# A change to a kernel

A Trainium2 kernel in raw Bass. Each change is traced through the code before it is run; then its result is given, and at the end why.

## The inputs

From the reference program:

~~~python
kernel_name = 'mk_pixart_seq_d2_seqx_r4_45ae61'
~~~

The reference program's inputs, by name, type and shape:

~~~text
x: float32 [64, 128, 256]
ctx_768: float32 [64, 128, 192]
cond_1024: float32 [64, 256]
L0_xcond_ln1_w: float32 [256]
L0_xcond_ln1_b: float32 [256]
L0_xcond_ln2_w: float32 [256]
L0_xcond_ln2_b: float32 [256]
L0_xcond_ln3_w: float32 [256]
L0_xcond_ln3_b: float32 [256]
L0_xcond_Wqkv: float32 [256, 768]
L0_xcond_bqkv: float32 [768]
L0_xcond_Wos: float32 [256, 256]
L0_xcond_bos: float32 [256]
L0_xcond_Wq: float32 [256, 256]
L0_xcond_bq: float32 [256]
L0_xcond_Wk: float32 [192, 256]
L0_xcond_bk: float32 [256]
L0_xcond_Wv: float32 [192, 256]
L0_xcond_bv: float32 [256]
L0_xcond_Woc: float32 [256, 256]
L0_xcond_boc: float32 [256]
L0_xcond_W1: float32 [256, 1024]
L0_xcond_b1: float32 [1024]
L0_xcond_W2: float32 [1024, 256]
L0_xcond_b2: float32 [256]
L0_xcond_Wmod: float32 [256, 1536]
L0_xcond_bmod: float32 [1536]
L1_xcond_ln1_w: float32 [256]
L1_xcond_ln1_b: float32 [256]
L1_xcond_g1_w: float32 [256, 256]
L1_xcond_g1_b: float32 [256]
L1_xcond_b1_w: float32 [256, 256]
L1_xcond_b1_b: float32 [256]
L1_xcond_ln2_w: float32 [256]
L1_xcond_ln2_b: float32 [256]
L1_xcond_g2_w: float32 [256, 256]
L1_xcond_g2_b: float32 [256]
L1_xcond_b2_w: float32 [256, 256]
L1_xcond_b2_b: float32 [256]
L1_xcond_sa_wq: float32 [256, 1024]
L1_xcond_sa_wkv: float32 [256, 2048]
L1_xcond_sa_wo: float32 [1024, 256]
L1_xcond_sa_bo: float32 [256]
L1_xcond_ca_lnc_w: float32 [192]
L1_xcond_ca_lnc_b: float32 [192]
L1_xcond_ca_wq: float32 [256, 1024]
L1_xcond_ca_wkv: float32 [192, 2048]
L1_xcond_ca_wo: float32 [1024, 256]
L1_xcond_ca_bo: float32 [256]
L1_xcond_ff_w1: float32 [256, 1024]
L1_xcond_ff_b1: float32 [1024]
L1_xcond_ff_w2: float32 [1024, 256]
L1_xcond_ff_b2: float32 [256]
~~~

## The kernel

This version passes the check below. Parts that the changes do not touch are left out, as marked.

~~~python
import concourse.bass as bass
from concourse import mybir
from concourse.alu_op_type import AluOpType as ALU
from collections import defaultdict, namedtuple
from contextlib import ExitStack
F = mybir.dt.float32
R = mybir.dt.float32r
ACT = mybir.ActivationFunctionType
AX = mybir.AxisListType.X
NB, T, D, CD, CH = 64, 128, 256, 192, 96
G = 4
NG = NB // G
NX = 4
NSTG = 3
NH = 3
NP0, NPT0 = 5, 6
NP1, NPT1 = 4, 4
L0 = "L0_xcond_"
L1 = "L1_xcond_"
KIND = "aafbbf"
STEP = {"a": 16, "b": 16, "f": 8}
SET = (0, 1, 2, 3, 3, 4)
CROSS = (1, 4)
ATT = {0: 0, 1: 1, 3: 2, 4: 3}
FFN = {2: 0, 5: 1}
WFF = {2: ("W1", "W2", "b1"), 5: ("f1", "f2", "ff_b1")}
T0 = {0: 45}
END = {}
# ... lines 29 to 31 left out
FIRST, LAST = T0[0] - 45, END[5] + 20
Tile = namedtuple("Tile", "n p a g b u")
Half = namedtuple("Half", "i p g b h")
Part = namedtuple("Part", "p g c i")
Batch = namedtuple("Batch", "p g b")
PLANS = (
    (("Wqkv", 128, 2, 768), ("Wos", 128, 2, 256), ("Wq", 128, 2, 256), ("Wk", CH, 2, 256), ("Wv", CH, 2, 256),
     ("Woc", 128, 2, 256), ("W1", 128, 2, 1024), ("W2", 128, 8, 256)),
    (("sq", 128, 2, 1024), ("skv", 128, 2, 2048), ("so", 128, 8, 256)),
    (("cq", 128, 2, 1024), ("ckv", CH, 2, 2048), ("co", 128, 8, 256)),
    (("f1", 128, 2, 1024), ("f2", 128, 8, 256)),
)
W = {}
# ... lines 45 to 47 left out
        W[_key] = (_off, _rows, _c, _n)
        _off += _c * _n
SOURCE = {k: L0 + k for k in ("Wqkv", "Wos", "Wq", "Wk", "Wv", "Woc", "W1", "W2")}
SOURCE.update(sq=L1 + "sa_wq", skv=L1 + "sa_wkv", so=L1 + "sa_wo", cq=L1 + "ca_wq", ckv=L1 + "ca_wkv", co=L1 + "ca_wo",
              f1=L1 + "ff_w1", f2=L1 + "ff_w2")
ROWS = {}
# ... lines 54 to 60 left out
    def __init__(self, e):
        self.e, self.seen = e, {}
    def wait_ge(self, sem, value):
        if value > self.seen.get(sem.name, 0):
            self.seen[sem.name] = value
            self.e.wait_ge(sem, value)
class Banks:
    def __init__(self):
        self.at, self.back, self.turn = {}, {}, defaultdict(int)
    def add(self, use, banks, sem, value):
        bank = banks[self.turn[banks] % len(banks)]
        self.turn[banks] += 1
        self.at[use] = bank, self.back.get(bank, (sem, 0))
        self.back[bank] = (sem, value)
    def bank(self, use):
        return self.at[use][0]
    def free(self, use):
        return self.at[use][1]
class Ring:
    def __init__(self, size):
        self.size, self.at, self.back = size, {}, []
    def add(self, use, sem, value):
        self.at[use] = len(self.back)
        self.back.append((sem, value))
    def slot(self, use):
        return self.at[use] % self.size
    def free(self, use):
        k = self.at[use] - self.size
        return self.back[k] if k >= 0 else (self.back[0][0], 0)
def schedule():
    at = defaultdict(list)
    n = half = 0
    for p, kind in enumerate(KIND):
        for g in range(NG):
# ... lines 95 to 114 left out
            if p in CROSS:
# ... lines 116 to 119 left out
                        at["c_norm", tg - 11 + b // 2].append(Batch(p, g, b))
                    at["c_root", tg - 12].append((p, g))
                for c in range(2):
                    at["c_turn", tg - (13 if p == 1 else 6) + c].append(Part(p, g, c, 0))
                    at["c_hf", tg - (12 if p == 1 else 6) + c].append(Part(p, g, c, 0))
                    at["c_split", tg - (11 if p == 1 else 5) + c].append(Part(p, g, c, 0))
            for b in range(G):
                at["bias", tg + b * (2 if kind == "a" else 1)].append(Batch(p, g, b))
            if kind == "f":
# ... lines 129 to 170 left out
    chunks = [(T0[0] - 20, "Wqkv", 0), (T0[0] - 20, "Wqkv", 1)]
    for i, key in enumerate(("Wos", "Wq", "Wk", "Wv", "Woc")):
# ... lines 173 to 175 left out
    for i, (key, c) in enumerate((("sq", 0), ("sq", 1), ("skv", 0), ("skv", 1))):
# ... lines 177 to 181 left out
    for w, (tick, key, c) in enumerate(chunks):
# ... lines 183 to 186 left out
def build(nc, a, out):
    ctx = ExitStack()
    with ctx:
        def sb(name, shape, dt=F, stack=ctx):
            return stack.enter_context(nc.sbuf_tensor(name, shape, dt))
        def sem(name):
            return ctx.enter_context(nc.semaphore("s_" + name))
        STG = [sb(f"STG{i}", [128, 1024]) for i in range(NSTG)]
        WH = sb("WH", [128, 8192], R)
        WL = sb("WL", [128, 8192], R)
        X = [sb(f"X{i}", [128, G, D]) for i in range(NX)]
        Z = sb("Z", [128, G, D])
        HF = [sb(f"HF{i}", [128, 2, 512]) for i in range(2)]
        HH = [sb(f"HH{i}", [128, 2, 512], R) for i in range(NH)]
        HL = [sb(f"HL{i}", [128, 2, 512], R) for i in range(NH)]
        NM = [sb(f"NM{i}", [128, 8]) for i in range(2)]
        NM0 = [sb(f"NM0_{i}", [128, 8]) for i in range(3)]
        RL = [sb(f"RL{i}", [128, 4]) for i in range(NP0)]
        ST = [sb(f"ST{i}", [128, G, 6]) for i in range(2)]
        MV = [sb(f"MV{i}", [128, G, 2]) for i in range(2)]
        VE = [sb(f"VE{i}", [128, G]) for i in range(2)]
        RS = [sb(f"RS{i}", [128, G]) for i in range(2)]
        CST, CMV, CVE, CRS = (sb(k, s) for k, s in (("CST", [128, G, 6]), ("CMV", [128, G, 2]), ("CVE", [128, G]), ("CRS", [128, G])))
        MODS = sb("MODS", [128, 5, 2, NB])
        MODB = sb("MODB", [128, 5, 2, NB])
        ID = sb("ID", [128, 128])
        MASK = sb("MASK", [128, 2])
        ROPE = sb("ROPE", [128, 4, 64])
        COL = sb("COL", [128, 64])
        CCOL = sb("CCOL", [CH, 4])
        MH = sb("MH", [128, G])
        TB = sb("TB", [128, 4, D])
        V = [sb(f"V{i}", [128, 512]) for i in range(3)]
        before, soft, gated, spare, first, second = (ExitStack() for _ in range(6))
        with before:
            PRO = sb("PRO", [128, 8448], stack=before)
        with soft:
            PR = [sb(f"PR{i}", [128, 512], stack=soft) for i in range(NP0)]
            PT = [sb(f"PT{i}", [128, 512], stack=soft) for i in range(NPT0)]
        with gated:
            GF = [sb(f"GF{i}", [128, 512], stack=gated) for i in range(3)]
            GL = [sb(f"GL{i}", [128, 512], R, stack=gated) for i in range(4)]
            GH = [sb(f"GH{i}", [128, 512], R, stack=gated) for i in range(4)]
# ... lines 230 to 233 left out
        sb("SHARED", [128, 512 * (NP0 + NPT0)])
        OH = [sb(f"OH{i}", [128, 2, 128], R) for i in range(3)]
        OL = [sb(f"OL{i}", [128, 2, 128], R) for i in range(3)]
        CX = [sb(f"CX{i}", [128, G, CD]) for i in range(2)]
        with first:
            AH = [sb(f"AH{i}", [128, 2, 512], R, stack=first) for i in range(2)]
            AL = [sb(f"AL{i}", [128, 2, 512], R, stack=first) for i in range(2)]
            ONES = sb("ONES", [128, 512], R, stack=first)
            BK = sb("BK", [128, 2, 256], R, stack=first)
        with second:
            KT = [sb(f"KT{i}", [128, 512], stack=second) for i in range(2)]
            OH1 = [sb(f"OH1{i}", [128, 4, 128], R, stack=second) for i in range(2)]
            OL1 = [sb(f"OL1{i}", [128, 4, 128], R, stack=second) for i in range(2)]
            ZZ = [sb(f"ZZ{i}", [128, 2, 512], stack=second) for i in range(2)]
            QT = [sb(f"QT{i}", [128, 512], stack=second) for i in range(2)]
        KBH, KBL = ([w[:, 4096 + 2048 * i:6144 + 2048 * i].rearrange("p (c e n) -> p c e n", c=2, e=2) for i in range(2)] for w in (WH, WL))
        BANKS = ctx.enter_context(nc.psum_tensor("BANKS", [128, 8, 512], F))
        PS = [BANKS[:, i, :] for i in range(8)]
        SCR = nc.dram_tensor("x_scratch", [NB, T, D], F, kind="Internal").ap()
        ROWB = PRO[0:64, 7680:7808]
        CROWB = PRO[0:4, 7808:7808 + CH]
        BKF = PRO[0:1, 7936:8448].rearrange("p (i n) -> p i n", i=2)
        CND = PRO[0:NB, 5120:5376]
        SIG = PRO[0:NB, 5376:5632]
        SIL = PRO[0:NB, 5632:5888]
        SLT = PRO[:, 5888:6016].rearrange("p (c b) -> p c b", c=2)
        CNT = PRO[:, 6016:6144].rearrange("p (c b) -> p c b", c=2)
        MOD = PRO[:, 6144:6144 + 20 * NB].rearrange("p (m b) -> p m b", m=20)
        s_ident, s_mask, s_rope, s_rows, s_crows, s_cond, s_wmod, s_wgb, s_bkin = (
            sem(k) for k in ("ident", "mask", "rope_in", "rows", "crows", "cond", "wmod", "wgb", "bkin"))
# ... lines 264 to 266 left out
        s_cin = [sem(f"cin{i}") for i in range(2)]
        s_win = [sem(f"win{i}") for i in range(NSTG)]
        s_pro_t, s_col, s_silu, s_sil, s_slt, s_mod_mm, s_mod, s_mods, s_half, s_vzero, s_bkz, s_bk = (
            sem(k) for k in ("pro_t", "col", "silu", "sil", "slt", "mod_mm", "mod", "mods", "half", "vzero", "bkz", "bk"))
        s_whi, s_wlo = sem("whi"), sem("wlo")
        s_st, s_mv, s_ve, s_rs, s_z = (sem(k) for k in ("st", "mv", "ve", "rs", "z"))
        s_cst, s_cmv, s_cve, s_crs, s_cz = (sem(k) for k in ("cst", "cmv", "cve", "crs", "cz"))
        s_turn, s_hf, s_hh, s_hl = (sem(k) for k in ("turn", "hf", "hh", "hl"))
        s_bias, s_res = sem("bias"), sem("res")
        s_q, s_ah, s_al, s_k, s_kbh, s_kbl, s_v, s_vd = (sem(k) for k in ("q", "ah", "al", "k", "kbh", "kbl", "v", "vd"))
        s_s0, s_nm0, s_s, s_nm, s_exp, s_rl, s_nrm, s_t, s_pt_a, s_pt_d, s_pv0, s_pv = (
            sem(k) for k in ("s0", "nm0", "s", "nm", "exp", "rl", "nrm", "t", "pt_a", "pt_d", "pv0", "pv"))
        s_oh, s_ol, s_y = sem("oh"), sem("ol"), sem("y")
        s_qk, s_rc, s_rt, s_zz, s_qt, s_qt_c, s_kt, s_kt_c, s_v1, s_va = (
            sem(k) for k in ("qk", "rc", "rt", "zz", "qt", "qt_copied", "kt", "kt_copied", "v1", "va"))
        s_up, s_gf, s_gh, s_gl, s_dn = (sem(k) for k in ("up", "gf", "gh", "gl", "dn"))
        at, chunks = schedule()
        ticks = range(FIRST, LAST)
        NL0 = 2 * 16 * NG
        def xq(p, g):
            return NG * p + g
        def cq(p, g):
            return (NG if p == 4 else 0) + g
        def npr(t):
            k = t.n % NL0
            return (k % NP1, k - NP1) if t.n >= NL0 else (k % NP0, k - NP0)
        def npt(t):
            k = t.n % NL0
            return (k % NPT1, k - NPT1) if t.n >= NL0 else (k % NPT0, k - NPT0)
        def pt_done(t):
            if t.n >= NL0:
                return s_pt_a, NL0 // 4 + t.n - NL0 + 1
            return (s_pt_a, t.n // 4 + 1) if t.u == 3 else (s_pt_d, 3 * (t.n // 4) + t.u + 1)
        def o_use(x):
            return NL0 // 4 + x.i
        def ffj(p, g, j):
            return 8 * (NG * FFN[p] + g) + j
        w_ready = {}
        for w, (_, key, c) in enumerate(chunks):
            w_ready[key] = w + 1
            w_ready[key, c] = w + 1
# ... lines 308 to 311 left out
        for key in ("sq", "skv"):
# ... lines 313 to 322 left out
        def last_half(p, g):
            return 8 * (NG * (ATT[p] - 2) + g) + 7
        hid, hparts = Ring(NH), {}
        tp, pj = Banks(), Ring(2)
        TWO, FOUR = (4, 5), (4, 5, 6, 7)
        for tick in ticks:
# ... lines 329 to 337 left out
        for tick in ticks:
# ... lines 339 to 369 left out
        def h_of(p, g, context=False):
            return hid.at[context, p, g], hid.slot((context, p, g))
        def wview(buf, key):
            off, rows, c, n = W[key]
            return buf[0:rows, off:off + c * n].rearrange("p (c n) -> p c n", c=c)
        def col(name, j=0):
            return COL[:, ROWS[name] + j:ROWS[name] + j + 1]
        def wchunk(key, c):
            off, rows, cc, n = W[key]
            size = 768 if key == "Wqkv" else 1024
            return rows, size * c, min(size, cc * n - size * c), off + size * c
        block = ctx.enter_context(nc.Block())
        @block.sync
        def _(e):
# ... lines 384 to 388 left out
                v = src[key] if key in src else a[key]
                n = {"bqk": 4, "b1": 8, "ff_b1": 8, "bmod": 12}.get(key, 2)
                e.dma_start(ROWB[r:r + n, :], v.rearrange("(r c) -> r c", c=128)).then_inc(s_rows, 16)
            e.dma_start(CROWB[0:2, :], a[L1 + "ca_lnc_w"].rearrange("(r c) -> r c", c=CH)).then_inc(s_crows, 16)
            e.dma_start(CROWB[2:4, :], a[L1 + "ca_lnc_b"].rearrange("(r c) -> r c", c=CH)).then_inc(s_crows, 16)
            e.dma_start(CND, a["cond_1024"]).then_inc(s_cond, 16)
            e.dma_start(PRO[:, 0:3072].rearrange("p (c n) -> p c n", c=2),
                        a[L0 + "Wmod"].rearrange("(c p) n -> p c n", p=128)).then_inc(s_wmod, 16)
            def biases(p):
                names = {0: (L0 + "bos", None), 1: (L0 + "boc", L0 + "bv"), 2: (L0 + "b2",), 3: (L1 + "sa_bo",), 4: (L1 + "ca_bo",),
                         5: (L1 + "ff_b2",)}[p]
                for i, key in enumerate(names):
                    v = a[L0 + "bqkv"][512:768] if key is None else a[key]
                    if p > 1:
                        q.wait_ge(s_bias, 64 * (p - 1))
                    e.dma_start(TB[:, 2 * (p % 2) + i, :], v.partition_broadcast(128)).then_inc(s_tb[p], 16)
            for tick in ticks:
# ... lines 406 to 421 left out
                for w, key, c in at["w_load", tick]:
                    rows, lo, m, _ = wchunk(key, c)
                    off, _, cc, n = W[key]
                    q.wait_ge(s_wlo, w - NSTG + 1)
                    if n >= 768:
                        c0, k0 = divmod(lo, n)
                        src = a[SOURCE[key]].rearrange("(c p) n -> p c n", p=rows)[:, c0, k0:k0 + m]
                        e.dma_start(STG[w % NSTG][0:rows, 0:m], src).then_inc(s_win[w % NSTG], 16)
                    else:
                        c0, c1 = lo // n, (lo + m) // n
                        src = a[SOURCE[key]].rearrange("(c p) n -> p c n", p=rows)[:, c0:c1, :]
                        e.dma_start(STG[w % NSTG][0:rows, 0:m].rearrange("p (c n) -> p c n", n=n), src).then_inc(s_win[w % NSTG], 16)
                for p, g in at["load_c", tick]:
                    u = cq(p, g)
                    if u >= 2:
                        pp, gg = (4, g - 2) if p == 4 and g >= 2 else (1, (u - 2) % NG)
                        q.wait_ge(s_turn, hparts["c_turn", Part(pp, gg, 1, 0)] + 1)
                    e.dma_start(CX[u % 2][:, :, :], a["ctx_768"][G * g:G * g + G].rearrange("b t d -> t b d")).then_inc(s_cin[u % 2], 16)
                done = [(x.p, x.g) for x in at["res0", tick] if x.b == G - 1]
                done += [(x.p, x.g) for x in at["out", tick - 1] if x.b == G - 1 and x.h == 1]
                done += [(p, g) for p, g, j in at["down", tick - 1] if j == 7]
# ... lines 443 to 450 left out
        def _(e):
            q = Queue(e)
            def three(o, pieces, first=True, last=True):
                n = len(pieces)
                for i, (lh, ll, rh, rl) in enumerate(pieces):
                    e.matmul(o, lh, rh, start=first and i == 0, stop=False)
                    e.matmul(o, lh, rl, start=False, stop=False)
                    made = e.matmul(o, ll, rh, start=False, stop=last and i == n - 1)
                return made
            def project_t(key, col0, h, rows, bank, first=True):
                wh, wl = wview(WH, key), wview(WL, key)
                s = slice(col0, col0 + 128)
                return three(bank[:, :], [(wh[:, c, s], wl[:, c, s], HH[h][0:rows, c, :], HL[h][0:rows, c, :]) for c in range(2)], first)
            def project(key, col0, width, h, rows, b, bank):
                wh, wl = wview(WH, key), wview(WL, key)
                s, cols = slice(128 * b, 128 * b + 128), slice(col0, col0 + width)
                return three(bank[:, 0:width], [(HH[h][0:rows, c, s], HL[h][0:rows, c, s], wh[:, c, cols], wl[:, c, cols]) for c in range(2)])
            def modulation(sets, done):
                for s in sets:
                    for m in (range(4 * s, 4 * s + 4) if s < 3 else [12 + 2 * (s - 3) + i for i in (0, 1, 4, 5)]):
                        if m < 12:
                            ls = [PRO[:, 1536 * c + 128 * m:1536 * c + 128 * m + 128] for c in range(2)]
                            rhs = SLT
                            q.wait_ge(s_wmod, 16)
                        else:
                            k, j = divmod(m - 12, 2)
                            ls = [PRO[:, 3072 + 512 * k + 256 * c + 128 * j:3072 + 512 * k + 256 * c + 128 * j + 128] for c in range(2)]
                            rhs = CNT
                            q.wait_ge(s_wgb, 64)
                        bank = PS[done % 4]
                        q.wait_ge(s_mod, done - 3)
                        e.matmul(bank[:, 0:NB], ls[0], rhs[:, 0, :], start=True, stop=False)
                        e.matmul(bank[:, 0:NB], ls[1], rhs[:, 1, :], start=False, stop=True).then_inc(s_mod_mm, 1)
                        done += 1
            q.wait_ge(s_ident, 16)
            q.wait_ge(s_rows, 16 * len(ROWS))
            q.wait_ge(s_crows, 32)
            e.transpose(PS[4][:, 0:64], ROWB, ID[0:64, 0:64])
            e.transpose(PS[4][0:CH, 64:68], CROWB, ID[0:4, 0:4]).then_inc(s_pro_t, 1)
            q.wait_ge(s_sil, 1)
            for c in range(2):
                e.transpose(PS[5][:, 64 * c:64 * c + 64], SIL[:, 128 * c:128 * c + 128], ID[0:64, 0:64])
# ... lines 493 to 496 left out
            for tick in ticks:
# ... lines 498 to 513 left out
                for p, g, j in at["q", tick]:
                    u, h = h_of(p, g)
                    key = "Wq" if p == 1 else "Wqkv"
                    q.wait_ge(s_hl, 2 * u + 2)
                    q.wait_ge(s_wlo, w_ready[key])
                    q.wait_ge(*tp.free(("q", p, g, j)))
                    project_t(key, 128 * j, h, 128, PS[tp.bank(("q", p, g, j))]).then_inc(s_q, 1)
                for p, g, j in at["k", tick]:
                    u, h = h_of(p, g, p == 1)
                    key, col0 = ("Wk", 0) if p == 1 else ("Wqkv", 256)
                    q.wait_ge(s_hl, 2 * u + 2)
                    q.wait_ge(s_wlo, w_ready[key])
                    q.wait_ge(s_bk, 2)
                    q.wait_ge(*tp.free(("k", p, g, j)))
                    bank = PS[tp.bank(("k", p, g, j))]
                    e.matmul(bank[:, :], BK[:, p, 128 * j:128 * j + 128], ONES[:, :], start=True, stop=False)
                    project_t(key, col0 + 128 * j, h, W[key][1], bank, False).then_inc(s_k, 1)
                for x in at["v", tick]:
                    u, h = h_of(x.p, x.g, x.p == 1)
                    key = "Wv" if x.p == 1 else "Wqkv"
                    q.wait_ge(s_hl, 2 * u + 2)
                    q.wait_ge(s_wlo, w_ready[key])
                    q.wait_ge(*tp.free(("v", x)))
                    made = project(key, 0 if x.p == 1 else 512, D, h, W[key][1], x.b, PS[tp.bank(("v", x))])
                    made.then_inc(s_v, 1)
                for x in at["pv0", tick]:
                    vi = 4 * xq(x.p, x.g) + x.b
# ... lines 541 to 599 left out
                for x in at["c_turn", tick]:
                    bank = PS[tp.bank(("c_turn", x))]
                    u = cq(x.p, x.g)
                    q.wait_ge(s_cin[u % 2], 16 * (u // 2 + 1))
                    if x.p == 4:
                        q.wait_ge(s_cz, x.g + 1)
                    q.wait_ge(*tp.free(("c_turn", x)))
                    for b in range(G):
                        made = e.transpose(bank[0:CH, 128 * b:128 * b + 128], CX[u % 2][:, b, CH * x.c:CH * x.c + CH], ID[:, :])
                    made.then_inc(s_turn, 1)
                for x in at["scores", tick]:
                    q.wait_ge(s_exp, NL0 + 2 * x.i)
# ... lines 612 to 620 left out
                for x in at["v1", tick]:
                    u, h = h_of(x.p, x.g, x.p == 4)
                    key = "ckv" if x.p == 4 else "skv"
                    q.wait_ge(s_hl, 2 * u + 2)
                    q.wait_ge(s_wlo, w_ready[key])
                    q.wait_ge(*pj.free(("v1", x.i)))
                    made = project(key, 1024 + 512 * x.h, 512, h, W[key][1], x.b, PS[pj.slot(("v1", x.i))])
                    made.then_inc(s_v1, 1)
                for x in at["out", tick]:
                    key, c0, k = ("co" if x.p == 4 else "so"), 4 * x.h, x.i % 2
# ... lines 631 to 637 left out
                for x, i in at["qk", tick]:
                    u, h = h_of(x.p, x.g, x.p == 4 and i == 1)
                    key, col0 = (("ckv" if x.p == 4 else "skv"), 512 * x.h) if i else (("cq" if x.p == 4 else "sq"), 512 * x.h)
                    q.wait_ge(s_hl, 2 * u + 2)
                    q.wait_ge(s_wlo, w_ready[key, 2] if i else w_ready[key])
                    q.wait_ge(*pj.free(("qk", x.i, i)))
                    project(key, col0, 512, h, W[key][1], x.b, PS[pj.slot(("qk", x.i, i))]).then_inc(s_qk, 1)
                for p, g, j in at["up", tick]:
                    u, h = h_of(p, g)
                    q.wait_ge(s_hl, 2 * u + 2)
                    q.wait_ge(s_wlo, w_ready[WFF[p][0]])
                    q.wait_ge(s_exp, NL0 if p == 2 else 2 * NL0)
                    q.wait_ge(*pj.free(("up", p, g, j)))
                    project_t(WFF[p][0], 128 * j, h, 128, PS[pj.slot(("up", p, g, j))]).then_inc(s_up, 1)
                for p, g, j in at["down", tick]:
                    f = ffj(p, g, j)
                    wh, wl = wview(WH, WFF[p][1]), wview(WL, WFF[p][1])
# ... lines 655 to 668 left out
        def _(e):
# ... lines 670 to 672 left out
            for tick in ticks:
# ... lines 674 to 729 left out
                    e.activation(QT[x.i % 2][:, :], PS[tp.bank(("q_turn", x.i))][:, :], ACT.Copy).then_inc(s_qt_c, 1)
                for x in at["c_hf", tick]:
                    u, _ = h_of(x.p, x.g, True)
                    o, i = HF[u % 2][0:CH, x.c, :], PS[tp.bank(("c_turn", x))][0:CH, :]
                    q.wait_ge(s_turn, hparts["c_turn", x] + 1)
                    q.wait_ge(s_hl, 2 * u + x.c - 3)
                    if x.p == 4:
# ... lines 737 to 758 left out
                    e.activation(GF[f % 3][:, :], PS[pj.slot(("up", p, g, j))][:, :], ACT.Gelu, bias=col(WFF[p][2], j)).then_inc(s_gf, 1)
                for w, key, c in at["w_split", tick]:
                    rows, _, m, o = wchunk(key, c)
                    q.wait_ge(s_win[w % NSTG], 16 * (w // NSTG + 1))
                    if (key, c) in w_free:
                        q.wait_ge(*w_free[key, c])
                    e.activation(WH[0:rows, o:o + m], STG[w % NSTG][0:rows, 0:m], ACT.Copy).then_inc(s_whi, 1)
        @block.vector
        def _(e):
            q = Queue(e)
            def modulation(sets, done):
                for s in sets:
                    for m in (range(4 * s, 4 * s + 4) if s < 3 else [12 + 2 * (s - 3) + i for i in (0, 1, 4, 5)]):
                        if m < 12:
                            bias = col("bmod", m)
                        else:
                            k, j = divmod(m - 12, 2)
                            bias = col(L1 + ("g1_b", "g2_b", "b1_b", "b2_b")[k], j)
                        q.wait_ge(s_mod_mm, done + 1)
                        e.tensor_scalar(MOD[:, m, :], PS[done % 4][:, 0:NB], bias, None, ALU.add, ALU.bypass).then_inc(s_mod, 1)
                        done += 1
                    q.wait_ge(s_mod, done)
                    for c in range(2):
                        if s < 3:
                            shift, scale = MOD[:, 4 * s + c, :], MOD[:, 4 * s + 2 + c, :]
                            w, b = col(f"{L0}ln{s + 1}_w", c), col(f"{L0}ln{s + 1}_b", c)
                        else:
                            scale, shift = MOD[:, 12 + 2 * (s - 3) + c, :], MOD[:, 16 + 2 * (s - 3) + c, :]
                            w, b = col(f"{L1}ln{s - 2}_w", c), col(f"{L1}ln{s - 2}_b", c)
                        e.tensor_scalar(MODS[:, s, c, :], scale, 1.0, w, ALU.add, ALU.mult)
                        e.tensor_scalar(MODB[:, s, c, :], scale, 1.0, b, ALU.add, ALU.mult).then_inc(s_slt, 1)
                        q.wait_ge(s_slt, 2 + 2 * s + c)
                        made = e.tensor_tensor(MODB[:, s, c, :], MODB[:, s, c, :], shift, ALU.add)
                    made.then_inc(s_mods, 1)
# ... lines 793 to 798 left out
            e.tensor_tensor(SIL, CND, SIG, ALU.mult).then_inc(s_sil, 1)
            q.wait_ge(s_pro_t, 1)
            e.tensor_copy(COL[:, :], PS[4][:, 0:64])
            e.tensor_copy(CCOL[:, :], PS[4][0:CH, 64:68]).then_inc(s_col, 1)
            q.wait_ge(s_col, 1)
            q.wait_ge(s_pro_t, 2)
            e.tensor_copy(CNT, PS[5][:, 128:256].rearrange("p (c b) -> p c b", c=2))
            e.tensor_copy(SLT, PS[5][:, 0:128].rearrange("p (c b) -> p c b", c=2)).then_inc(s_slt, 1)
            modulation([0], 0)
            for tick in ticks:
# ... lines 809 to 834 left out
                        q.wait_ge(s_y, o_use(x) + 1)
                        q.wait_ge(s_bias, 4 * u + x.b + 1)
                        e.tensor_tensor(xb, PS[7][:, 0:D], xb, ALU.add).then_inc(s_res, 1)
                for x in at["v_out", tick]:
                    vi = 4 * xq(x.p, x.g) + x.b
                    bank = PS[tp.bank(("v", x))]
                    q.wait_ge(s_v, vi + 1)
# ... lines 842 to 910 left out
                    e.tensor_scalar(VE[u % 2][:, :], MV[u % 2][:, :, 1], 1e-5, None, ALU.add, ALU.bypass).then_inc(s_ve, 1)
                for x in at["c_stats", tick]:
                    u = cq(x.p, x.g)
                    q.wait_ge(s_cin[u % 2], 16 * (u // 2 + 1))
                    e.bn_stats(CST[:, x.b, :], CX[u % 2][:, x.b, :]).then_inc(s_cst, 1)
                    q.wait_ge(s_cst, 4 * x.g + x.b + 1)
                    e.bn_aggr(CMV[:, x.b, :], CST[:, x.b, :]).then_inc(s_cmv, 1)
                for x in at["c_norm", tick]:
# ... lines 919 to 927 left out
                for x in at["c_split", tick]:
                    u, k = h_of(x.p, x.g, True)
                    q.wait_ge(s_hf, hparts["c_turn", x] + 1)
                    q.wait_ge(*hid.free((True, x.p, x.g)))
                    e.tensor_copy(HH[k][0:CH, x.c, :], HF[u % 2][0:CH, x.c, :]).then_inc(s_hh, 1)
                for x, i in at["qk", tick]:
                    bank = PS[pj.slot(("qk", x.i, i))]
                    p3 = bank[:, :].rearrange("p (h d) -> p h d", h=8)
# ... lines 936 to 964 left out
        def _(e):
# ... lines 966 to 971 left out
            for tick in ticks:
# ... lines 973 to 980 left out
                for x in at["c_split", tick]:
                    u, k = h_of(x.p, x.g, True)
                    q.wait_ge(s_hh, 2 * u + x.c + 1)
                    e.tensor_tensor(HL[k][0:CH, x.c, :], HF[u % 2][0:CH, x.c, :], HH[k][0:CH, x.c, :].bitcast(F), ALU.subtract).then_inc(s_hl, 1)
                for x, i in at["qk", tick]:
                    z = ZZ[x.i % 2][:, i, :]
                    q.wait_ge(s_rt, 2 * x.i + i + 1)
# ... lines 988 to 1007 left out
_INS = ["x", "ctx_768", "cond_1024"] + [L0 + k for k in (
# ... lines 1009 to 1012 left out
def _constants():
    import numpy as np
    f = np.float32
    inv = (f(1.0) / np.power(f(10000.0), np.arange(0, 64, 2, dtype=f) / f(64))).astype(f)
    ang = (np.arange(128, dtype=f)[:, None] * inv[None, :]).astype(f).astype(np.float64)
    s, c = np.sin(ang), np.cos(ang)
    cs = np.repeat(c, 2, axis=1)
    sn = np.stack([-s, s], axis=-1).reshape(128, 64)
    rope = np.stack([cs / 8, sn / 8, cs, sn], axis=1).astype(f)
    mask = (0.25 * (np.arange(128)[:, None] // 16 % 2 == np.arange(2)[None, :])).astype(f)
    return {"c_ident": np.eye(128, dtype=f), "c_mask": mask, "c_rope": rope}
def kernel(**inputs):
# ... lines 1025 to 1029 left out
    for name, arr in [(n, inputs[n]) for n in _INS] + list(_constants().items()):
        arr = np.ascontiguousarray(arr)
        arrays["in_" + name] = arr
        aps[name] = nc.dram_tensor("in_" + name, arr.shape, mybir.dt.from_np(arr.dtype), kind="ExternalInput").ap()
    out = nc.dram_tensor("out_0", (NB, T, D), F, kind="ExternalOutput").ap()
# ... lines 1035 to 1038 left out
~~~

## The check

Each version is built for the chip and then run in the instruction-level simulator with its race detector on. The run must end, and the outputs must be finite and agree with the reference within bounds. A version can fail by a data race, a semaphore race, a deadlock, NaN or inf, wrong values, a read of memory that it has not written, or a refusal by the build. The simulator fills memory that was never written with NaN and refuses most reads of bytes that still belong to an earlier tile.

## Change 1, to the kernel above

~~~diff
--- before.py
+++ after.py
@@ -7,7 +7,7 @@
 R = mybir.dt.float32r
 ACT = mybir.ActivationFunctionType
 AX = mybir.AxisListType.X
-NB, T, D, CD, CH = 64, 128, 256, 192, 96
+NB, T, D, CD = 64, 128, 256, 192
 G = 4
 NG = NB // G
 NX = 4
@@ -15,6 +15,7 @@
 NH = 3
 NP0, NPT0 = 5, 6
 NP1, NPT1 = 4, 4
+CONTEXT = ("Wk", "Wv", "ckv")
 L0 = "L0_xcond_"
 L1 = "L1_xcond_"
 KIND = "aafbbf"
@@ -35,10 +36,10 @@
 Part = namedtuple("Part", "p g c i")
 Batch = namedtuple("Batch", "p g b")
 PLANS = (
-    (("Wqkv", 128, 2, 768), ("Wos", 128, 2, 256), ("Wq", 128, 2, 256), ("Wk", CH, 2, 256), ("Wv", CH, 2, 256),
+    (("Wqkv", 128, 2, 768), ("Wos", 128, 2, 256), ("Wq", 128, 2, 256), ("Wk", 128, 2, 256), ("Wv", 128, 2, 256),
      ("Woc", 128, 2, 256), ("W1", 128, 2, 1024), ("W2", 128, 8, 256)),
     (("sq", 128, 2, 1024), ("skv", 128, 2, 2048), ("so", 128, 8, 256)),
-    (("cq", 128, 2, 1024), ("ckv", CH, 2, 2048), ("co", 128, 8, 256)),
+    (("cq", 128, 2, 1024), ("ckv", 128, 2, 2048), ("co", 128, 8, 256)),
     (("f1", 128, 2, 1024), ("f2", 128, 8, 256)),
 )
 W = {}
@@ -213,7 +214,7 @@
         MASK = sb("MASK", [128, 2])
         ROPE = sb("ROPE", [128, 4, 64])
         COL = sb("COL", [128, 64])
-        CCOL = sb("CCOL", [CH, 4])
+        CCOL = sb("CCOL", [128, 4])
         MH = sb("MH", [128, G])
         TB = sb("TB", [128, 4, D])
         V = [sb(f"V{i}", [128, 512]) for i in range(3)]
@@ -251,7 +252,7 @@
         PS = [BANKS[:, i, :] for i in range(8)]
         SCR = nc.dram_tensor("x_scratch", [NB, T, D], F, kind="Internal").ap()
         ROWB = PRO[0:64, 7680:7808]
-        CROWB = PRO[0:4, 7808:7808 + CH]
+        CROWB = PRO[0:4, 7808:7936]
         BKF = PRO[0:1, 7936:8448].rearrange("p (i n) -> p i n", i=2)
         CND = PRO[0:NB, 5120:5376]
         SIG = PRO[0:NB, 5376:5632]
@@ -301,6 +302,10 @@
             return NL0 // 4 + x.i
         def ffj(p, g, j):
             return 8 * (NG * FFN[p] + g) + j
+        arrived, came = {}, [0] * NSTG
+        for w, (_, key, c) in enumerate(chunks):
+            came[w % NSTG] += 16 * {"Wk": 3, "Wv": 3, "ckv": 1 + c // 2}.get(key, 1)
+            arrived[w] = came[w % NSTG]
         w_ready = {}
         for w, (_, key, c) in enumerate(chunks):
             w_ready[key] = w + 1
@@ -389,8 +394,10 @@
                 v = src[key] if key in src else a[key]
                 n = {"bqk": 4, "b1": 8, "ff_b1": 8, "bmod": 12}.get(key, 2)
                 e.dma_start(ROWB[r:r + n, :], v.rearrange("(r c) -> r c", c=128)).then_inc(s_rows, 16)
-            e.dma_start(CROWB[0:2, :], a[L1 + "ca_lnc_w"].rearrange("(r c) -> r c", c=CH)).then_inc(s_crows, 16)
-            e.dma_start(CROWB[2:4, :], a[L1 + "ca_lnc_b"].rearrange("(r c) -> r c", c=CH)).then_inc(s_crows, 16)
+            for r, key in ((0, L1 + "ca_lnc_w"), (2, L1 + "ca_lnc_b")):
+                e.dma_start(CROWB[r:r + 1, :], a[key][0:128].unsqueeze(0)).then_inc(s_crows, 16)
+                for i in range(2):
+                    e.dma_start(CROWB[r + 1:r + 2, 64 * i:64 * i + 64], a[key][128:CD].unsqueeze(0)).then_inc(s_crows, 16)
             e.dma_start(CND, a["cond_1024"]).then_inc(s_cond, 16)
             e.dma_start(PRO[:, 0:3072].rearrange("p (c n) -> p c n", c=2),
                         a[L0 + "Wmod"].rearrange("(c p) n -> p c n", p=128)).then_inc(s_wmod, 16)
@@ -423,14 +430,26 @@
                     rows, lo, m, _ = wchunk(key, c)
                     off, _, cc, n = W[key]
                     q.wait_ge(s_wlo, w - NSTG + 1)
-                    if n >= 768:
+                    stage, ready = STG[w % NSTG], s_win[w % NSTG]
+                    if key == "ckv":
+                        c0, k0 = divmod(lo, n)
+                        if c0 == 0:
+                            e.dma_start(stage[:, 0:m], a[SOURCE[key]][0:128, k0:k0 + m]).then_inc(ready, 16)
+                        else:
+                            e.dma_start(stage[0:64, 0:m], a[SOURCE[key]][128:CD, k0:k0 + m]).then_inc(ready, 16)
+                            e.dma_start(stage[64:128, 0:m], a[SOURCE[key]][128:CD, k0:k0 + m]).then_inc(ready, 16)
+                    elif key in CONTEXT:
+                        e.dma_start(stage[:, 0:n], a[SOURCE[key]][0:128, :]).then_inc(ready, 16)
+                        e.dma_start(stage[0:64, n:2 * n], a[SOURCE[key]][128:CD, :]).then_inc(ready, 16)
+                        e.dma_start(stage[64:128, n:2 * n], a[SOURCE[key]][128:CD, :]).then_inc(ready, 16)
+                    elif n >= 768:
                         c0, k0 = divmod(lo, n)
                         src = a[SOURCE[key]].rearrange("(c p) n -> p c n", p=rows)[:, c0, k0:k0 + m]
-                        e.dma_start(STG[w % NSTG][0:rows, 0:m], src).then_inc(s_win[w % NSTG], 16)
+                        e.dma_start(stage[0:rows, 0:m], src).then_inc(ready, 16)
                     else:
                         c0, c1 = lo // n, (lo + m) // n
                         src = a[SOURCE[key]].rearrange("(c p) n -> p c n", p=rows)[:, c0:c1, :]
-                        e.dma_start(STG[w % NSTG][0:rows, 0:m].rearrange("p (c n) -> p c n", n=n), src).then_inc(s_win[w % NSTG], 16)
+                        e.dma_start(stage[0:rows, 0:m].rearrange("p (c n) -> p c n", n=n), src).then_inc(ready, 16)
                 for p, g in at["load_c", tick]:
                     u = cq(p, g)
                     if u >= 2:
@@ -457,14 +476,23 @@
                     e.matmul(o, lh, rl, start=False, stop=False)
                     made = e.matmul(o, ll, rh, start=False, stop=last and i == n - 1)
                 return made
-            def project_t(key, col0, h, rows, bank, first=True):
+            def project_t(key, col0, h, bank, first=True):
                 wh, wl = wview(WH, key), wview(WL, key)
                 s = slice(col0, col0 + 128)
-                return three(bank[:, :], [(wh[:, c, s], wl[:, c, s], HH[h][0:rows, c, :], HL[h][0:rows, c, :]) for c in range(2)], first)
-            def project(key, col0, width, h, rows, b, bank):
+                if key not in CONTEXT:
+                    return three(bank[:, :], [(wh[:, c, s], wl[:, c, s], HH[h][:, c, :], HL[h][:, c, :]) for c in range(2)], first)
+                three(bank[:, :], [(wh[:, 0, s], wl[:, 0, s], HH[h][:, 0, :], HL[h][:, 0, :])], first, False)
+                e.matmul(bank[:, :], wh[:, 1, s], HH[h][:, 1, :], start=False, stop=False)
+                return e.matmul(bank[:, :], wl[:, 1, s], HH[h][:, 1, :], start=False, stop=True)
+            def project(key, col0, width, h, b, bank):
                 wh, wl = wview(WH, key), wview(WL, key)
                 s, cols = slice(128 * b, 128 * b + 128), slice(col0, col0 + width)
-                return three(bank[:, 0:width], [(HH[h][0:rows, c, s], HL[h][0:rows, c, s], wh[:, c, cols], wl[:, c, cols]) for c in range(2)])
+                o = bank[:, 0:width]
+                if key not in CONTEXT:
+                    return three(o, [(HH[h][:, c, s], HL[h][:, c, s], wh[:, c, cols], wl[:, c, cols]) for c in range(2)])
+                three(o, [(HH[h][:, 0, s], HL[h][:, 0, s], wh[:, 0, cols], wl[:, 0, cols])], True, False)
+                e.matmul(o, HH[h][:, 1, s], wh[:, 1, cols], start=False, stop=False)
+                return e.matmul(o, HH[h][:, 1, s], wl[:, 1, cols], start=False, stop=True)
             def modulation(sets, done):
                 for s in sets:
                     for m in (range(4 * s, 4 * s + 4) if s < 3 else [12 + 2 * (s - 3) + i for i in (0, 1, 4, 5)]):
@@ -484,9 +512,9 @@
                         done += 1
             q.wait_ge(s_ident, 16)
             q.wait_ge(s_rows, 16 * len(ROWS))
-            q.wait_ge(s_crows, 32)
+            q.wait_ge(s_crows, 96)
             e.transpose(PS[4][:, 0:64], ROWB, ID[0:64, 0:64])
-            e.transpose(PS[4][0:CH, 64:68], CROWB, ID[0:4, 0:4]).then_inc(s_pro_t, 1)
+            e.transpose(PS[4][:, 64:68], CROWB, ID[0:4, 0:4]).then_inc(s_pro_t, 1)
             q.wait_ge(s_sil, 1)
             for c in range(2):
                 e.transpose(PS[5][:, 64 * c:64 * c + 64], SIL[:, 128 * c:128 * c + 128], ID[0:64, 0:64])
@@ -517,7 +545,7 @@
                     q.wait_ge(s_hl, 2 * u + 2)
                     q.wait_ge(s_wlo, w_ready[key])
                     q.wait_ge(*tp.free(("q", p, g, j)))
-                    project_t(key, 128 * j, h, 128, PS[tp.bank(("q", p, g, j))]).then_inc(s_q, 1)
+                    project_t(key, 128 * j, h, PS[tp.bank(("q", p, g, j))]).then_inc(s_q, 1)
                 for p, g, j in at["k", tick]:
                     u, h = h_of(p, g, p == 1)
                     key, col0 = ("Wk", 0) if p == 1 else ("Wqkv", 256)
@@ -527,14 +555,14 @@
                     q.wait_ge(*tp.free(("k", p, g, j)))
                     bank = PS[tp.bank(("k", p, g, j))]
                     e.matmul(bank[:, :], BK[:, p, 128 * j:128 * j + 128], ONES[:, :], start=True, stop=False)
-                    project_t(key, col0 + 128 * j, h, W[key][1], bank, False).then_inc(s_k, 1)
+                    project_t(key, col0 + 128 * j, h, bank, False).then_inc(s_k, 1)
                 for x in at["v", tick]:
                     u, h = h_of(x.p, x.g, x.p == 1)
                     key = "Wv" if x.p == 1 else "Wqkv"
                     q.wait_ge(s_hl, 2 * u + 2)
                     q.wait_ge(s_wlo, w_ready[key])
                     q.wait_ge(*tp.free(("v", x)))
-                    made = project(key, 0 if x.p == 1 else 512, D, h, W[key][1], x.b, PS[tp.bank(("v", x))])
+                    made = project(key, 0 if x.p == 1 else 512, D, h, x.b, PS[tp.bank(("v", x))])
                     made.then_inc(s_v, 1)
                 for x in at["pv0", tick]:
                     vi = 4 * xq(x.p, x.g) + x.b
@@ -605,7 +633,8 @@
                         q.wait_ge(s_cz, x.g + 1)
                     q.wait_ge(*tp.free(("c_turn", x)))
                     for b in range(G):
-                        made = e.transpose(bank[0:CH, 128 * b:128 * b + 128], CX[u % 2][:, b, CH * x.c:CH * x.c + CH], ID[:, :])
+                        cx = CX[u % 2][:, b, 128:CD].unsqueeze(1).broadcast_to([128, 2, 64]) if x.c else CX[u % 2][:, b, 0:128]
+                        made = e.transpose(bank[:, 128 * b:128 * b + 128], cx, ID[:, :])
                     made.then_inc(s_turn, 1)
                 for x in at["scores", tick]:
                     q.wait_ge(s_exp, NL0 + 2 * x.i)
@@ -624,7 +653,7 @@
                     q.wait_ge(s_hl, 2 * u + 2)
                     q.wait_ge(s_wlo, w_ready[key])
                     q.wait_ge(*pj.free(("v1", x.i)))
-                    made = project(key, 1024 + 512 * x.h, 512, h, W[key][1], x.b, PS[pj.slot(("v1", x.i))])
+                    made = project(key, 1024 + 512 * x.h, 512, h, x.b, PS[pj.slot(("v1", x.i))])
                     made.then_inc(s_v1, 1)
                 for x in at["out", tick]:
                     key, c0, k = ("co" if x.p == 4 else "so"), 4 * x.h, x.i % 2
@@ -641,14 +670,14 @@
                     q.wait_ge(s_hl, 2 * u + 2)
                     q.wait_ge(s_wlo, w_ready[key, 2] if i else w_ready[key])
                     q.wait_ge(*pj.free(("qk", x.i, i)))
-                    project(key, col0, 512, h, W[key][1], x.b, PS[pj.slot(("qk", x.i, i))]).then_inc(s_qk, 1)
+                    project(key, col0, 512, h, x.b, PS[pj.slot(("qk", x.i, i))]).then_inc(s_qk, 1)
                 for p, g, j in at["up", tick]:
                     u, h = h_of(p, g)
                     q.wait_ge(s_hl, 2 * u + 2)
                     q.wait_ge(s_wlo, w_ready[WFF[p][0]])
                     q.wait_ge(s_exp, NL0 if p == 2 else 2 * NL0)
                     q.wait_ge(*pj.free(("up", p, g, j)))
-                    project_t(WFF[p][0], 128 * j, h, 128, PS[pj.slot(("up", p, g, j))]).then_inc(s_up, 1)
+                    project_t(WFF[p][0], 128 * j, h, PS[pj.slot(("up", p, g, j))]).then_inc(s_up, 1)
                 for p, g, j in at["down", tick]:
                     f = ffj(p, g, j)
                     wh, wl = wview(WH, WFF[p][1]), wview(WL, WFF[p][1])
@@ -730,7 +759,7 @@
                     e.activation(QT[x.i % 2][:, :], PS[tp.bank(("q_turn", x.i))][:, :], ACT.Copy).then_inc(s_qt_c, 1)
                 for x in at["c_hf", tick]:
                     u, _ = h_of(x.p, x.g, True)
-                    o, i = HF[u % 2][0:CH, x.c, :], PS[tp.bank(("c_turn", x))][0:CH, :]
+                    o, i = HF[u % 2][:, x.c, :], PS[tp.bank(("c_turn", x))][:, :]
                     q.wait_ge(s_turn, hparts["c_turn", x] + 1)
                     q.wait_ge(s_hl, 2 * u + x.c - 3)
                     if x.p == 4:
@@ -759,7 +788,7 @@
                     e.activation(GF[f % 3][:, :], PS[pj.slot(("up", p, g, j))][:, :], ACT.Gelu, bias=col(WFF[p][2], j)).then_inc(s_gf, 1)
                 for w, key, c in at["w_split", tick]:
                     rows, _, m, o = wchunk(key, c)
-                    q.wait_ge(s_win[w % NSTG], 16 * (w // NSTG + 1))
+                    q.wait_ge(s_win[w % NSTG], arrived[w])
                     if (key, c) in w_free:
                         q.wait_ge(*w_free[key, c])
                     e.activation(WH[0:rows, o:o + m], STG[w % NSTG][0:rows, 0:m], ACT.Copy).then_inc(s_whi, 1)
@@ -799,7 +828,7 @@
             e.tensor_tensor(SIL, CND, SIG, ALU.mult).then_inc(s_sil, 1)
             q.wait_ge(s_pro_t, 1)
             e.tensor_copy(COL[:, :], PS[4][:, 0:64])
-            e.tensor_copy(CCOL[:, :], PS[4][0:CH, 64:68]).then_inc(s_col, 1)
+            e.tensor_copy(CCOL[:, :], PS[4][:, 64:68]).then_inc(s_col, 1)
             q.wait_ge(s_col, 1)
             q.wait_ge(s_pro_t, 2)
             e.tensor_copy(CNT, PS[5][:, 128:256].rearrange("p (c b) -> p c b", c=2))
@@ -929,7 +958,7 @@
                     u, k = h_of(x.p, x.g, True)
                     q.wait_ge(s_hf, hparts["c_turn", x] + 1)
                     q.wait_ge(*hid.free((True, x.p, x.g)))
-                    e.tensor_copy(HH[k][0:CH, x.c, :], HF[u % 2][0:CH, x.c, :]).then_inc(s_hh, 1)
+                    e.tensor_copy(HH[k][:, x.c, :], HF[u % 2][:, x.c, :]).then_inc(s_hh, 1)
                 for x, i in at["qk", tick]:
                     bank = PS[pj.slot(("qk", x.i, i))]
                     p3 = bank[:, :].rearrange("p (h d) -> p h d", h=8)
@@ -981,7 +1010,8 @@
                 for x in at["c_split", tick]:
                     u, k = h_of(x.p, x.g, True)
                     q.wait_ge(s_hh, 2 * u + x.c + 1)
-                    e.tensor_tensor(HL[k][0:CH, x.c, :], HF[u % 2][0:CH, x.c, :], HH[k][0:CH, x.c, :].bitcast(F), ALU.subtract).then_inc(s_hl, 1)
+                    low, r = (HH[k], slice(64, 128)) if x.c else (HL[k], slice(0, 128))
+                    e.tensor_tensor(low[r, x.c, :], HF[u % 2][r, x.c, :], HH[k][r, x.c, :].bitcast(F), ALU.subtract).then_inc(s_hl, 1)
                 for x, i in at["qk", tick]:
                     z = ZZ[x.i % 2][:, i, :]
                     q.wait_ge(s_rt, 2 * x.i + i + 1)
~~~

### Trace

1. The hunks in order:
   - Constants: `CH` goes and `CONTEXT` names "Wk", "Wv", "ckv".
   - PLANS: those three weights get 128 rows.
   - CCOL becomes [128, 4]; CROWB widens from 96 to 128 columns of PRO.
   - `arrived` gives cumulative s_win targets per stage.
   - CROWB is filled by six DMAs on s_crows.
   - w_load: split and duplicated DMAs into STG.
   - `project_t`/`project` lose `rows` and gain a context branch.
   - PE prologue: s_crows 96, 128-row CROWB transpose. Call sites q, k, v, v1, qk and up are updated.
   - c_turn transposes a repeated 64-column slice for c=1.
   - c_hf uses 128 partitions; w_split waits `arrived[w]`.
   - CCOL copy and c_split copy on Vector use 128 partitions.
   - c_split on GpSimd: for c=1 the low part is written into HH[64:128].

2. Constants. Does any printed line still use `CH`? Each printed use (PLANS, CCOL and the copy into it, CROWB, its loads and its transpose, c_turn, c_hf, c_split) is replaced. Lines left out cannot be read for it; the printed ones hold none.

3. Weight layout. `_off += _c * _n` does not use the row count, so offsets stay as they were. `wview` now spans 128 partitions. The w_split writes to WH rise from 96 to 128 rows in the same columns. Earlier occupants of those columns are 128-row weights, or KBH/KBL over all partitions, and the weights' matmuls read all rows at once. Thus a wait on `w_free` that orders rows 0..95 against such a matmul orders rows 96..127 too. The list itself is partly left out.

4. Prologue rows. CROWB is columns 7808..7935; ROWB ends at 7807 and BKF begins at 7936, so there is no overlap. Are all 4 x 128 elements written before the transpose? Row 0 gets `a[key][0:128]`; row 1 gets elements 128..191 at columns 0..63 and again at 64..127; rows 2 and 3 do the same for the bias. Six DMAs times 16 is 96, and `q.wait_ge(s_crows, 96)` needs every one. Partial counts from several DMAs cannot satisfy it. The transpose gives [128, 4] in PS[4] columns 64..67, next to columns 0..63 of the COL transpose. CCOL columns 0, 1 are scale and 2, 3 bias, the old order. The old CCOL had `CH` rows, so its reader in c_hf (left out) must follow its width.

   Do later tiles overlay CROWB differently? PRO overlaps later allocations, since it is made on a stack closed before SHARED. SHARED takes 5632 columns, OH and OL 1536, so CX[0] would lie at 7168..7935 if the omitted lines add nothing. The 32 added columns fall in the same tile as ROWB and the old CROWB, and the same transposes read them. No new pair of accesses needs an order.

5. Stage counts. "Wk" and "Wv" are one chunk each (m = 512) and get three DMAs; "ckv" has four chunks of 1024, where `divmod(1024 * c, 2048)` gives c0 = 0, 0, 1, 1. `1 + c // 2` gives 1, 1, 2, 2, matching the branches.
   First trips: w=0, 1 are Wqkv with arrived 16, 16 on slots 0, 1. A Wk chunk on a slot standing at 16 gives arrived 64, from 16 + 48. A later ckv c=2 adds 32 to its slot, and the last ckv, c=3, adds 32 to its own.
   Could increments of w+3 satisfy the wait for w? The sync queue holds `q.wait_ge(s_wlo, w - NSTG + 1)`, so w+3 is issued only after the low split of w, which follows its high split. The total therefore contains only required DMAs, which answers the Trainium skill's DMA warning that two transfers sharing a semaphore can be confused.
   Is every byte that the split reads written? Wk: `stage[:, 0:256]`, then both halves of 256..511. ckv c0=1: partitions 0..63 and 64..127, each 1024 wide. The read is STG[0:128, 0:m], complete.

6. Context turn. CX[..., 128:192] goes `unsqueeze(1)` to [128, 1, 64] and broadcasts to [128, 2, 64]; steps are row, 0, 1. Partitions come from dim 0 and later dims are element steps, as the Trainium skill's SBUF page requires. It flattens to 128 columns, and the output is [128, 128] in one bank: partitions 0..63 and 64..127 both hold features 128..191. For c=0 it is a plain 128 x 128. Could the builder's transpose insist on a two-dimensional input? No printed line shows its shape check; this remains a build risk rather than a finding. Four calls fill 512 columns, exactly 2 KiB. The whole-bank wait `tp.free` precedes them, so the added quadrant has the same guard.

7. HF and split. c_hf reads 128 x 512 after s_turn and writes HF[u % 2][:, c, :]. Its reuse wait `2 * u + x.c - 3` equals 2(u-2)+c+1, the GpSimd subtract of two uses back; that subtract itself waits for s_hh, so the Vector read is covered as well.
   Vector copies the rounded high part to all 128 partitions of HH after s_hf and `hid.free`. GpSimd waits `s_hh >= 2u + c + 1`. For c=0 it writes HL[:, 0, :] fully. For c=1 it writes HH[64:128, 1, :] = HF - HH on the same partitions. Does the in-place write spoil its own input? Each element is read and written at one address with equal patterns; all three operands start at partition 64 in SBUF, and the output dtype is float32r. No cross-core partition is involved.
   Every PE consumer waits `s_hl >= 2*u + 2`, which follows both subtracts. The next reuse of HH waits `hid.free` on consumers that had waited s_hl, so the new GpSimd write precedes the next Vector copy.

8. Arithmetic. At c=1 HH holds (xh; xl), and WH, WL hold (wh; wh), (wl; wl). `wh` times HH gives xh·wh + xl·wh; `wl` times HH gives xh·wl + xl·wl. That is the three-product sum plus a small, more exact term. HL[:, 1, :] for a context use is stale or unwritten; does any context branch read it? Only `HL[h][:, 0, ...]` appears there. Ordinary keys read HL chunk 1 from their own uses, outside c_split.
   Feature order is 0..127 then 128..191 on both sides, in weights, CCOL and CX.

9. Groups. For k, the BK matmul has start=True, then `first` is False; `three(..., first, False)` leaves stop off until the last matmul. For v, v1 and qk with i=1, start is True on the first only. The returned instruction is the last one, so `.then_inc` marks full completion. In qk with i=0, key "cq" or "sq" takes the ordinary branch. For "ckv" with i=1 columns 0..1023 lie in chunks 0 and 2, and `w_ready[key, 2]` is as before. All six call sites drop `rows` consistently.

10. Weighing. No certain fault appears. The riskiest new access is the GpSimd write into HH[64:128, 1, :], closed by `q.wait_ge(s_hh, 2 * u + x.c + 1)` before and `q.wait_ge(s_hl, 2 * u + 2)` after. The residual risk is a build refusal of the zero-step three-dimensional transpose operand. The forecast is that the version will pass.

Verdict before the run: it passes the check (chance of passing: 85 in 100).

### Result

The version was refused by the build.

~~~text
AssertionError: matmul: the stationary operand (lhsT) lowers to [[768, 128], [0, 2], [1, 64]], which must be a [K, M] pattern with exactly one free dimension (got 3 dims including the partition dim); slice or rearrange lhsT so its free dims merge (the compiler back end: "RHS AP can only have one free dimension")
  line 1065, in kernel: build(nc, aps, out)
  line 469, in build: @block.tensor
  line 637, in _: made = e.transpose(bank[:, 128 * b:128 * b + 128], cx, ID[:, :])
~~~

## Trying a fix

Steps 6 and 10 raised this refusal only as a risk. In the message, 768 is the row step of CX, G * CD = 4 * 192, over 128 partitions; [0, 2] and [1, 64] come from `unsqueeze(1).broadcast_to([128, 2, 64])` in the changed `cx` line for `x.c` equal to 1. `e.transpose` makes its input the stationary operand, which may have one free dimension, and steps 0 and 1 cannot merge. One repair is to put features 128..191 into both halves of the bank from plain slices. Columns 64..191 already put them on partitions 64..127; a second transpose of columns 128..191 then replaces partitions 0..63. Both use only an output starting at partition 0, and CX needs no more space. No other printed stationary operand is broadcast.

~~~diff
--- before.py
+++ after.py
@@ -634,6 +634,7 @@
                     q.wait_ge(*tp.free(("c_turn", x)))
                     for b in range(G):
-                        cx = CX[u % 2][:, b, 128:CD].unsqueeze(1).broadcast_to([128, 2, 64]) if x.c else CX[u % 2][:, b, 0:128]
-                        made = e.transpose(bank[:, 128 * b:128 * b + 128], cx, ID[:, :])
+                        made = e.transpose(bank[:, 128 * b:128 * b + 128], CX[u % 2][:, b, 64 * x.c:64 * x.c + 128], ID[:, :])
+                        if x.c:
+                            made = e.transpose(bank[0:64, 128 * b:128 * b + 128], CX[u % 2][:, b, 128:CD], ID[:, :])
                     made.then_inc(s_turn, 1)
                 for x in at["scores", tick]:
~~~

Each stationary input is now one contiguous run of 128 or 64 columns. The second transpose overwrites partitions 0..63 in TensorE order, and `made` is the last instruction, so `s_turn` still rises once per part and its targets hold. New risks are a race report on the overwrite and a later refusal that this error hid, such as a left-out CCOL reader in c_hf. Both weigh less than the evidence for passing. Chance of passing: 84 in 100.

The patched version failed with a data race.

~~~text
RaceCondition: Serialization hazard (Pool instruction with Q7 core 4 reading SBUF partitions 64-79 then Pool instruction with Q7 core 0 reading SBUF partitions 64-79): the earlier instruction is Pool instruction #373 and engine Pool is only synchronized with Pool instructions through #368 when the current instruction issues; two Q7 cores both reading, or both writing, the same 16 SBUF partitions at the same time can corrupt data and hang the Pool engine (seen on trn2 hardware). Make the Pool engine wait for the earlier instruction's completion before it issues the current one.
Earlier instruction:
I-63740 :  PL TensorTensor wait:S[s_rl]>=246 out=[dt.float32@PR0_set:[[512, 128], [1, 512]]] in=[dt.float32@PR0_set:[[512, 128], [1, 512]], dt.float32@RL0_set:[[4, 128], [1, 4], [0, 128]]] op=AluOpType.mult  update:S[s_nrm]++1
Current instruction:
[cut]
~~~

### A second try, on top of the first

The first fault is gone; another that it hid now shows, since the build ended and the simulator ran. The message sets a Pool multiply over 128 partitions of PR0, where Q7 core 4 reads partitions 64-79, against one where core 0 reads them, with Pool #373 finished only through #368. The current instruction is cut off, but the changed Pool `c_split` line fits: for `x.c` equal to 1, `slice(64, 128)` starts its operands at partition 64, so core 0 serves 64-79. A repair must wait on both sides of that subtract or start it at partition 0. The latter needs no left-out counts: with HH zero on 0..63 and high on 64..127, one full HF - HH, stored as float32r, gives high below and low above.

~~~diff
--- before.py
+++ after.py
@@ -960,5 +960,8 @@
                     q.wait_ge(s_hf, hparts["c_turn", x] + 1)
                     q.wait_ge(*hid.free((True, x.p, x.g)))
-                    e.tensor_copy(HH[k][:, x.c, :], HF[u % 2][:, x.c, :]).then_inc(s_hh, 1)
+                    if x.c:
+                        e.tensor_scalar(HH[k][0:64, x.c, :], HF[u % 2][0:64, x.c, :], 0.0, None, ALU.mult, ALU.bypass)
+                    r = slice(64 * x.c, 128)
+                    e.tensor_copy(HH[k][r, x.c, :], HF[u % 2][r, x.c, :]).then_inc(s_hh, 1)
                 for x, i in at["qk", tick]:
                     bank = PS[pj.slot(("qk", x.i, i))]
@@ -1012,6 +1015,6 @@
                     u, k = h_of(x.p, x.g, True)
                     q.wait_ge(s_hh, 2 * u + x.c + 1)
-                    low, r = (HH[k], slice(64, 128)) if x.c else (HL[k], slice(0, 128))
-                    e.tensor_tensor(low[r, x.c, :], HF[u % 2][r, x.c, :], HH[k][r, x.c, :].bitcast(F), ALU.subtract).then_inc(s_hl, 1)
+                    low = HH[k] if x.c else HL[k]
+                    e.tensor_tensor(low[:, x.c, :], HF[u % 2][:, x.c, :], HH[k][:, x.c, :].bitcast(F), ALU.subtract).then_inc(s_hl, 1)
                 for x, i in at["qk", tick]:
                     z = ZZ[x.i % 2][:, i, :]
~~~

The subtract now covers partitions 0..127, so core 4 keeps 64-79 as in the multiply. The Vector zeroing precedes the copy that raises `s_hh`, so the count stays one per part and the in-order engine covers both writes, as with MODS and MODB. Risks: the Pool engine's float32r rounding must match Vector's for the high half, and another left-out access may have been hidden behind this stop. Chance of passing: 82 in 100.

The patched version passed the check.

The run confirms the patch for the check; it was not run on a chip. Both faults are cured: the refused operand is gone, and the subtract starts at partition 0. The message cuts off the current instruction. That it was this subtract is inferred from the diff, where this is the only printed Pool instruction that the change moved to partition 64, and the passing run bears it out. The words "with Pool #373 finished only through #368" misread the message: #373 is the earlier instruction, the multiply, and Pool was synchronized with its own instructions only through #368. Given up are one short transpose per batch, one Vector zeroing for each part with `x.c` equal to 1, and a subtract over half the partitions for that part. "A repair must wait on both sides of that subtract or start it at partition 0" is too narrow: Vector could do the subtract.

## Why change 1 failed

The rule comes from the message: a stationary operand has exactly one free dimension. The Trainium skill's TensorE page gives a transpose as `out = in.T @ identity` and a matmul as `lhsT.T @ rhs`, so the transposed data is the stationary operand. These two free dims would merge only if the outer step equalled inner count times inner step, 64 × 1; a repeat has step 0. Before the change the slice `CH * x.c:CH * x.c + CH` had one free dim.

The second fault has its own rule. The Q7 cores are counted from the operand's start partition, and nothing holds one core back for another's work on the previous Pool instructions. Two instructions that start at different partitions can thus put two cores on the same 16, both reading or both writing, which needs a completion wait or an explicit drain between them; that hazard is real on trn2. Before the change both `c_split` subtracts used `0:CH`, so each core kept its own partitions. `s_hh` orders Vector before Pool, and `s_hl` orders Pool before PE; by the message Pool was synchronized with its own work only through #368, so neither made it wait for the multiply #373.

On a chip. The build refuses this version, so no program exists and nothing reaches a chip.

The trace in hindsight. Step 6 went wrong. It wrote "It flattens to 128 columns" for an operand it had just described as "steps are row, 0, 1". The rule that partitions come from dim 0 answers another question, whether later dims move across partitions. The step never identified the transposed data as the stationary operand, and left the shape check open. Step 10 named this refusal as the residual risk, yet forecast a pass at 85.

Step 7 went wrong too. It noted that "all three operands start at partition 64" and concluded "No cross-core partition is involved". It looked at the subtract alone, and not at the Pool instructions around it that start at partition 0. Step 10 then called the write closed by `s_hh` and `s_hl`, neither of which orders it after the Pool instructions just before it.

The counts in steps 4 and 5 hold on recount: six `s_crows` DMAs give 96, and `1 + c // 2` gives 1, 1, 2, 2. The products of step 8 are those that the patched version computes: `HH` still ends with high over low, and its outputs agreed with the reference.

To carry over. When a change feeds a broadcast or otherwise reshaped view to a matmul or transpose as the stationary operand, write out its [step, count] pairs and check that the free dims merge into one. A zero-step repeat of a run of several elements does not merge. When a change moves a Pool instruction's start partition, compare which core serves which partitions with the Pool instructions around it.
